# A change to a kernel

A Trainium2 kernel in raw Bass. Each change is traced through the code before it is run; then its result is given, and at the end why.

## The inputs

From the reference program:

~~~python
kernel_name = 'mk_adaln_ffn_d2_seqx_r8_b864f3'
~~~

The reference program's inputs, by name, type and shape:

~~~text
x: float32 [32, 128, 128]
cond_1024: float32 [32, 128]
L0_cond_W_z: float32 [128, 128]
L0_cond_U_z: float32 [128, 128]
L0_cond_C_z: float32 [128, 128]
L0_cond_b_z: float32 [128]
L0_cond_W_r: float32 [128, 128]
L0_cond_U_r: float32 [128, 128]
L0_cond_C_r: float32 [128, 128]
L0_cond_b_r: float32 [128]
L0_cond_W: float32 [128, 128]
L0_cond_U: float32 [128, 128]
L0_cond_C: float32 [128, 128]
L0_cond_b: float32 [128]
L0_ffn_rW: float32 [128, 8]
L0_ffn_rb: float32 [8]
L0_ffn_W1: float32 [8, 128, 512]
L0_ffn_b1: float32 [8, 512]
L0_ffn_W2: float32 [8, 512, 128]
L0_ffn_b2: float32 [8, 128]
L0_ffn_sW1: float32 [2, 128, 512]
L0_ffn_sb1: float32 [2, 512]
L0_ffn_sW2: float32 [2, 512, 128]
L0_ffn_sb2: float32 [2, 128]
L1_cond_Wq1: float32 [128, 128]
L1_cond_bq1: float32 [128]
L1_cond_Wq2: float32 [128, 128]
L1_cond_bq2: float32 [128]
L1_cond_Wk1: float32 [128, 128]
L1_cond_bk1: float32 [128]
L1_cond_Wk2: float32 [128, 128]
L1_cond_bk2: float32 [128]
L1_cond_Wv: float32 [256, 128]
L1_cond_bv: float32 [128]
L1_cond_alpha: float32 []
L1_ffn_wg: float32 [128, 8]
L1_ffn_fc1_w: float32 [8, 512, 128]
L1_ffn_fc1_b: float32 [8, 512]
L1_ffn_fc2_w: float32 [8, 512, 128]
L1_ffn_fc2_b: float32 [8, 128]
L1_ffn_ln_gamma: float32 [128]
L1_ffn_ln_beta: float32 [128]
~~~

## The kernel

This version passes the check below. Parts that the changes do not touch are left out, as marked.

~~~python
from contextlib import ExitStack
import numpy as np
import concourse.bass as bass
from concourse import mybir
F32 = mybir.dt.float32
F32R = mybir.dt.float32r
U32 = mybir.dt.uint32
ALU = mybir.AluOpType
ACT = mybir.ActivationFunctionType
AX = mybir.AxisListType
P = 128
B, T = 32, 128
N = B * T
# ... lines 14 to 18 left out
TOPK = 2
STEPS = 8
CH = STEPS * B
NCH = N // CH
CT = CH // P
# ... lines 24 to 34 left out
def atleast(eng, sem, value):
    if isinstance(value, int) and value <= 0:
        return
    eng.wait_ge(sem, value)
DENSE = (0, 1, NCH - 1)
GROUPS = ((2, 9), (9, NCH - 1))
SPARSE = tuple(range(GROUPS[0][0], GROUPS[1][1]))
# ... lines 42 to 47 left out
MOE_ROWS = E * sum(REG)
# ... lines 49 to 65 left out
def job_units(first, last):
    return [("m", j, hb) for j in range(first, last) for hb in range(HB)]
# ... lines 68 to 72 left out
def stretches(c):
# ... lines 74 to 77 left out
    if c < NCH - 1:
        return [(shared_units(c - 1) + job_units(JOBS_UPTO[c], JOBS_UPTO[c + 1]), 2, 16)]
    return [(job_units(JOBS_UPTO[c], JOBS_UPTO[c + 1]), 0, 16)]
LAST_UNITS = job_units(NJG, NJ) + shared_units(NCH - 2) + shared_units(NCH - 1) + dense_units(NCH - 1)
class Slots:
    def __init__(self):
        self.scan, self.first, self.chunk_half = {}, {}, {}
        self.units, self.first_slot, self.unit_half = [], [], []
        s = 0
        for c in range(NCH):
# ... lines 88 to 94 left out
                for k in range(max(1, len(in_half[hf]))):
                    if in_half[hf]:
                        self.place(s, in_half[hf][k], hf if c <= 9 else len(self.units))
                    s += 1
        for k, u in enumerate(LAST_UNITS):
            self.chunk_half[s] = (NCH, k)
            self.place(s, u, k)
            s += 1
        self.second = {}
        nxt, at = 0, 0
        while nxt < len(self.units):
            if self.first_slot[nxt] + BEHIND <= at:
                self.second[at] = nxt
                nxt += 1
            at += 1
        self.n = at + 8
        second_slot = {u: t for t, u in self.second.items()}
        self.sums, self.sum_of = [], {}
        for u, (kind, a, q) in enumerate(self.units):
            if kind != "s" and q % HB == 0 or q == 0:
                self.sums.append((kind, a, q // HB if kind == "d" else 0))
            self.sum_of[u] = len(self.sums) - 1
        self.sum_ends = {second_slot[u] + 1: self.sum_of[u] for u in range(len(self.units)) if self.is_last(u)}
        self.cols, self.back = {}, {}
        self.job_first = {a: u for u, (kind, a, q) in enumerate(self.units) if kind == "m" and q == 0}
        for j, u in self.job_first.items():
            self.cols[self.first_slot[u] - 4] = j
            self.back[second_slot[u + HB - 1] + 3] = j
        self.mix = {}
        start = self.slot_of(NCH, 0)
        for c in SPARSE:
            k = c - GROUPS[group_of(c)][0]
            self.mix[start + (95 + 7 * k if group_of(c) else 18 + 8 * k)] = c
        self.n = max(self.n, max(self.mix) + 4)
    def place(self, s, u, half):
        self.unit_half.append(half)
        self.first[s] = len(self.units)
        self.units.append(u)
        self.first_slot.append(s)
    def slot_of(self, c, hf):
        return next(s for s, x in self.chunk_half.items() if x == (c, hf))
    def is_last(self, u):
        kind, a, q = self.units[u]
        return q == NSH * HB - 1 if kind == "s" else q % HB == HB - 1
    def is_first(self, u):
        kind, a, q = self.units[u]
        return q == 0 if kind == "s" else q % HB == 0
PLAN = Slots()
# ... lines 143 to 149 stand in the diff
    for s in range(PLAN.n):
        if s in PLAN.cols:
            out.append(("t", PLAN.cols[s]))
        if s in PLAN.first:
            out.append(("u", PLAN.first[s]))
    return out
W1_TURNS = w1_turns()
W1_TURN = {x: v for v, x in enumerate(W1_TURNS)}
def events(s):
    return PLAN.chunk_half.get(s, (None, None))
def sessions():
    out = [("x", 0), ("cond", 0)]
    for s in range(PLAN.n):
        c, hf = events(s)
        if c is not None:
            if c == 0 and hf == 2:
                out.append(("vec", 0))
            if c >= 1 and hf == 1:
                out.append(("gates", c - 1))
            if c - 1 in SPARSE and hf == 3:
                out.append(("rows", c - 1))
            if c - 1 in SPARSE and hf == 6:
                out.append(("rank", c - 1))
            if c - 1 in DENSE and hf == 6:
                out.append(("wt", c - 1))
            if c < NCH - 1 and hf == 9:
                out.append(("x", c + 1))
        if s - 1 in PLAN.mix:
            out.append(("mix", PLAN.mix[s - 1]))
    return out
SESSIONS = sessions()
BEFORE = {x: SESSIONS[i - 1] for i, x in enumerate(SESSIONS) if i}
PIECES = [(e, k) for e in range(NE0) for k in range(2)]
PIECE_AT = {(0, 3): 0, (0, 5): 1, (0, 8): 2, (0, 12): 3} | {(1 + i // 4, (2, 4, 6, 8)[i % 4]): 4 + i for i in range(16)}
PIECE_LOW_AT = {(c, hf + 1): i for (c, hf), i in PIECE_AT.items()}
TABLE_AT = {(b, 8 + k): (g, k) for g, (a, b) in enumerate(GROUPS) for k in range(8)} | {(b + 1, k): (g, 8 + k) for g, (a, b) in enumerate(GROUPS) for k in range(4)}
NSCAN, NSMALL = 13 * 16, 10 * 16
SETUP_DVE = 12
A1_DVE = 7
GATE_DELTA, GATE_MASKS, GATE_STEPS = CT + 1, 4 + 2 * CT, 6 + 2 * CT
RANK_STEPS, TABLE_STEPS, OUT_STEPS = 4, 18, 18
def build(nc, d, out):
    with ExitStack() as ctx:
        def sb(name, shape, dt=F32):
            return ctx.enter_context(nc.sbuf_tensor(name, shape, dt))
        def sem(name):
            return ctx.enter_context(nc.semaphore(name))
        bank = [ctx.enter_context(nc.psum_tensor(f"bank{i}", [P, 512], F32)) for i in range(8)]
        w_dram = nc.dram_tensor("w_dram", (len(DENSE), E, CH), F32, kind="Internal").ap()
        moe_rows = nc.dram_tensor("moe_rows", (MOE_ROWS, P), F32, kind="Internal").ap()
        moe_out = [nc.dram_tensor(f"moe_out{g}", (OUT_ROWS[g], P), F32, kind="Internal").ap() for g in range(2)]
        slots = nc.dram_tensor("slot_rows", (SLOT_ROWS, ROWW), F32, kind="Internal").ap()
        results = nc.dram_tensor("result_rows", (TOPK * N, P), F32, kind="Internal").ap()
# ... lines 203 to 230 left out
        def dispatch(gp, last_slot, g):
            gp.wait_ge(hid_ready, g + 1)
            gp.wait_ge(pos_ready, g + 1)
            for k in range(GRP * TOPK):
                i = g * GRP * TOPK + k
                gp.indirect_dma_start(out=slots, out_offset=bass.IndirectOffsetOnAxis(ap=posi[:, i:i + 1], axis=0),
                                      in_=hid_rows[:, i // TOPK, :], in_offset=None,
                                      bounds_check=last_slot, oob_is_err=False).then_inc(sent_rows, 16)
# ... lines 239 to 250 left out
def phase_scan(nc, d, m):
# ... lines 252 to 254 left out
    w_dram, slots, results, moe_rows, moe_out = m["w_dram"], m["slots"], m["results"], m["moe_rows"], m["moe_out"]
    alph, s1, a1, e1, a1_pe, a1_dve = (m[k] for k in ("alph", "s1", "a1", "e1", "a1_pe", "a1_dve"))
    BF16 = mybir.dt.bfloat16
    with ExitStack() as ctx:
# ... lines 259 to 292 left out
        pw = sb("pw", [P, NCH * CT * 2])
# ... lines 294 to 307 left out
        pos_all = sb("pos_all", [P, len(SPARSE) * CT * 2], U32)
        out_all = sb("out_all", [P, len(SPARSE) * CT * 2], U32)
# ... lines 310 to 330 left out
        hrow = [raw[0][:, i * CH:(i + 1) * CH] for i in range(2)]
# ... lines 332 to 345 left out
        zt_ready = sem("zt_ready"); zeros_ready = sem("zeros_ready"); filled = sem("filled"); const_ready = sem("const_ready")
# ... lines 347 to 350 left out
        h1_done = sem("h1_done0"); hidden_done = sem("hidden_done"); hi_ready = sem("hi_ready"); lo_done = sem("lo_done0")
        l2_done = sem("l2_done"); y_read = sem("y_read")
# ... lines 353 to 357 left out
        hrow_acc = sem("hrow_acc"); hrow_ready = sem("hrow_ready"); rank_acc = sem("rank_acc0"); rank_step = sem("rank_step"); rank_seen = sem("rank_seen")
        place_ready = sem("place_ready"); table_step = sem("table_step"); table_ready = sem("table_ready"); tiles_ready = sem("tiles_ready")
        sent_h = [sem(f"sent_h{i}") for i in range(2)]
# ... lines 361 to 373 left out
        def gf(u):
            return half(g_f[u % 2], u // 2 % 2)
        def ghi(u):
            return half(g_hi[u % 4], u // 4 % 2)
# ... lines 378 to 389 left out
        def of_chunk(a, c, w):
            k = c - GROUPS[group_of(c)][0] if c in SPARSE else 0
# ... lines 392 to 396 left out
        def weights_of(u, layer):
            kind, a, q = PLAN.units[u]
            hb = q % HB
            if kind == "m" and JOBS[a][1] == "d":
                k = DYN_JOBS.index(a) % 2
# ... lines 402 to 406 left out
        def h1_bias(u):
# ... lines 408 to 412 left out
            if JOBS[a][1] == "d":
                return db[DYN_JOBS.index(a) % 4][:, q:q + 1]
# ... lines 415 to 418 left out
        def small_bank_free(eng, what, c):
# ... lines 420 to 430 left out
            elif kind == "rows":
                eng.wait_ge(hrow_ready, SPARSE.index(b) + 1)
            elif kind == "rank":
                eng.wait_ge(rank_seen, SPARSE.index(b) + 1)
            elif kind == "wt":
                eng.wait_ge(wT_ready, DENSE.index(b) + 1)
            else:
                eng.wait_ge(mixed, SPARSE.index(b) + 1)
        with nc.Block() as block:
            @block.sync
            def _(sp):
# ... lines 442 to 445 left out
                def fill():
                    sp.wait_ge(zeros_ready, 1)
                    for g in range(2):
                        regions = moe_rows[GROUP_AT[g]:GROUP_AT[g] + E * REG[g], :].rearrange("(e r) c -> e r c", e=E)
                        sp.dma_start(regions[:, 0:CH, :].rearrange("e (p n) c -> p e (n c)", p=P), zeros.unsqueeze(1).broadcast_to([P, E, CT * P])).then_inc(filled, 16)
# ... lines 451 to 493 left out
                def tile_in(j):
                    g, kind, i = JOBS[j]
                    if j in (0, NJG):
                        for k in range(2):
                            sp.wait_ge(sent_h[k], 16 * TOPK * CT * sum(c % 2 == k for c in SPARSE if group_of(c) <= g))
# ... lines 499 to 505 left out
                    src = moe_rows[row:row + CH, :] if kind == "s" else moe_rows[bass.ds(row, CH), :]
                    sp.dma_start(xr[j % 2].rearrange("p (n c) -> p n c", c=P), src.rearrange("(n p) c -> p n c", p=P)).then_inc(rows_in[j % 2], 16)
                    if kind == "d":
                        t = DYN_JOBS.index(j)
# ... lines 510 to 514 left out
                        sp.dma_start(dw1_hi[t % 2][:].bitcast(F32), w_hi[:, bass.ds(e * (2 * H) + NSH * 2 * H, H)].bitcast(F32)).then_inc(dw1_in[t % 2], 16)
                        sp.dma_start(dw1_lo[t % 2][:].bitcast(F32), w_lo[:, bass.ds(e * (2 * H) + NSH * 2 * H, H)].bitcast(F32)).then_inc(dw1_in[t % 2], 16)
                        sp.dma_start(db[t % 4][:], bias5[:, bass.ds(e * (HB + 1), HB + 1)]).then_inc(db_in[t % 4], 16)
                def tile_second(j):
                    g, kind, i = JOBS[j]
                    if kind == "d":
                        t = DYN_JOBS.index(j)
                        if t == 1:
                            sp.wait_ge(filled, 32)
                        if t >= 2:
                            sp.wait_ge(l2_done, PLAN.job_first[DYN_JOBS[t - 2]] + HB)
                        e = sp.value_load(tile_e[g][0:1, i:i + 1], min_val=0, max_val=E - 1)
                        sp.dma_start(dw2_hi[t % 2][:].bitcast(F32), w_hi[:, bass.ds(e * (2 * H) + NSH * 2 * H + H, H)].bitcast(F32)).then_inc(dw2_in[t % 2], 16)
                        sp.dma_start(dw2_lo[t % 2][:].bitcast(F32), w_lo[:, bass.ds(e * (2 * H) + NSH * 2 * H + H, H)].bitcast(F32)).then_inc(dw2_in[t % 2], 16)
                def tile_out(j):
                    sp.wait_ge(yrow_ready, j + 1)
                    g, kind, i = JOBS[j]
                    row = (i if kind == "s" else E + i) * CH
                    sp.dma_start(moe_out[g][row:row + CH, :].rearrange("(n p) c -> p n c", p=P), yrow[j % 2].rearrange("p (n c) -> p n c", c=P)).then_inc(y_stored[j % 2], 16)
                def weights_row(c):
                    k = DENSE.index(c)
                    sp.wait_ge(wT_ready, k + 1)
                    sp.dma_start(w_dram[k], wT[:]).then_inc(w_out, 16)
                    sp.wait_ge(w_out, (k + 1) * 16)
                    sp.wait_ge(w_lo_dve, (4, 8, 2 * NE0)[k])
                    if k == 2:
                        sp.wait_ge(x1_dense, 1)
                    sp.dma_start(wb[k], w_dram[k].rearrange("e n -> (e n)").rearrange("(a n) -> a n", a=1).broadcast_to([P, E * CH])).then_inc(wb_ready[k], 16)
                def attention_weights():
                    for dst, src in ((raw[0][:, 0:P], d["L1_cond_Wq2"]), (raw[0][:, P:2 * P], d["L1_cond_Wk2"]),
                                     (raw[0][:, 2 * P:3 * P], d["L1_cond_Wv"][P:2 * P, :]), (m["wv1"][:], d["L1_cond_Wv"][0:P, :]),
                                     (m["bvc"][:], d["L1_cond_bv"].rearrange("(p a) -> p a", a=1)),
                                     (m["beta_b"][:], d["L1_ffn_ln_beta"].rearrange("(a p) -> a p", a=1).broadcast_to([P, P])),
                                     (m["wg"][:], d["L1_ffn_wg"])):
                        sp.dma_start(dst, src).then_inc(m["att_in"], 16)
                next_x(2)
                weights_row(0)
                next_x(3)
                weights_row(1)
                for n in range(4, 7):
                    next_x(n)
                spare_slots()
                for n in range(7, 10):
                    next_x(n)
                sp.wait_ge(w_lo_dve, 2 * NE0)
                sp.wait_ge(bias5_ready, 2)
                k = 0
                for c in range(9, NCH + 1):
                    if c + 1 < NCH:
                        next_x(c + 1)
                    upto = NJ + 4 if c == NCH else sum(1 for j, u in PLAN.job_first.items() if PLAN.first_slot[u] < PLAN.slot_of(c + 1, 0))
                    while k < upto:
                        if k == 0:
                            tile_in(0)
                            tile_in(1)
                        if 0 < k and k + 1 < NJ:
                            tile_in(k + 1)
                        if k < NJ:
                            tile_second(k)
                        if k >= 4:
                            tile_out(k - 4)
                        if k == NJG + 2:
                            weights_row(NCH - 1)
                        k += 1
# ... lines 579 to 584 stand in the diff
                                 pattern=[[-1, P]], channel_multiplier=1).then_inc(ident_ready, 1)
                gp.iota(iota8[:], pattern=[[1, E]], base=0, channel_multiplier=0, allow_small_or_imprecise_dtypes=True).then_inc(ident_ready, 1)
                gp.memset(zeros, 0.0).then_inc(zeros_ready, 1)
                gp.memset(lowtri[:], 1.0).then_inc(const_ready, 1)
                gp.wait_ge(const_ready, 1)
                gp.affine_select(out=lowtri[:], in_=lowtri[:], compare_op=ALU.is_ge, fill=0.0, base=0, pattern=[[1, P]],
                                 channel_multiplier=-1).then_inc(const_ready, 1)
                gp.iota(steps_k[:], pattern=[[CH, GMAX - 1]], base=CH, channel_multiplier=0, allow_small_or_imprecise_dtypes=True).then_inc(const_ready, 1)
# ... lines 593 to 610 stand in the diff
                        done = (NJG, NJ)[g]
                        gp.wait_ge(y_stored[0], 16 * ((done + 1) // 2))
                        gp.wait_ge(y_stored[1], 16 * (done // 2))
                        gp.wait_ge(table_ready, OUT_STEPS * (g + 1))
                    atleast(gp, mix_acc, n - 1)
                    for k in range(CT):
                        for q in range(TOPK):
                            i = (n * CT + k) * TOPK + q
                            o = k * TOPK + q
                            gp.indirect_dma_start(out=yg[n % 2][:, o * P:(o + 1) * P], out_offset=None, in_=moe_out[g],
                                                  in_offset=bass.IndirectOffsetOnAxis(ap=out_all[:, i:i + 1], axis=0),
                                                  bounds_check=last_out[g], oob_is_err=False).then_inc(yg_in[n % 2], 16)
                gp.wait_ge(a1_dve, 5)
# ... lines 624 to 631 stand in the diff
            @block.tensor
            def _(pe):
                def turn_x(n):
                    pe.wait_ge(x_in, 16 * CT * (n + 1))
                    if n:
                        small_bank_free(pe, "x", n)
                    for k in range(CT):
                        t = pe.transpose(xt_cols[:, k * P:(k + 1) * P], xrows[:, k * P:(k + 1) * P], ident[:])
                    t.then_inc(xt_acc, 1)
                def prefill(n, q):
                    pe.wait_ge(x_split, 2 * n + 2)
                    dst = (half(bank[1], 0), half(bank[0], 0), half(bank[1], 1))[q].rearrange("p (s c) -> p s c", s=STEPS)
                    mm3(pe, dst, wx_hi[:, q * P:(q + 1) * P], wx_lo[:, q * P:(q + 1) * P],
                        x_hi[:].rearrange("p (s b) -> p s b", b=B), x_lo[:].rearrange("p (s b) -> p s b", b=B), q != 2, False)
                    for v in (vb_hi, vb_lo):
                        b_ = v[:, q * B:(q + 1) * B].unsqueeze(1).broadcast_to([P, STEPS, B])
                        t = pe.matmul(dst, identr[:], b_, start=False, stop=False, skip_group_check=True)
                    t.then_inc(prefilled, 1)
                def scan_half(n, hf):
                    c, t = n // STEPS, n % STEPS
                    ts = slice(t * B, (t + 1) * B)
                    last = h[c % 2][:, (t - 1) * B:t * B] if t else h[1 - c % 2][:, CH - B:CH]
                    if hf == 0:
                        pe.wait_ge(h_ready, n + 1)
                        pe.matmul(half(bank[0], 0)[:, ts], uh[:, P:2 * P], last, start=False, stop=False, skip_group_check=True).then_inc(r_acc, 1)
                        if t == 0:
                            prefill(c, 0)
                            prefill(c, 2)
                        pe.matmul(half(bank[1], 0)[:, ts], uh[:, 0:P], last, start=False, stop=False, skip_group_check=True).then_inc(z_acc, 1)
                    else:
                        pe.wait_ge(rh_ready, n + 1)
                        pe.wait_ge(z_tanh, n + 1)
                        pe.matmul(half(bank[1], 1)[:, ts], uh[:, 2 * P:3 * P], rh[:], start=False, stop=False, skip_group_check=True).then_inc(hh_acc, 1)
                        if t == STEPS - 1 and c + 1 < NCH:
                            prefill(c + 1, 1)
                def w1_free(turn):
                    if turn >= 3:
                        kind, i = W1_TURNS[turn - 3]
                        if kind == "u":
                            pe.wait_ge(hidden_done, HIDDEN_DONE[i])
                        else:
                            pe.wait_ge(cols_ready, 2 * i + 2)
                def turn_rows(j):
                    turn = W1_TURN[("t", j)]
                    pe.wait_ge(rows_in[j % 2], 16 * (j // 2 + 1))
                    w1_free(turn)
                    for k in range(CT):
                        t = pe.transpose(w1_bank(turn)[:, k * P:(k + 1) * P], xr[j % 2][:, k * P:(k + 1) * P], ident[:])
                    t.then_inc(cols_acc, 1)
                def first_layer(u):
                    kind, a, q = PLAN.units[u]
                    turn = W1_TURN[("u", u)]
                    if kind == "m":
                        x_h, x_l = xs_hi[a % 2], xs_lo[a % 2]
                        if q == 0:
                            pe.wait_ge(cols_ready, 2 * a + 2)
                            if is_dynamic(u):
                                t = DYN_JOBS.index(a)
# ... lines 690 to 703 left out
                def second_layer(u):
                    n = PLAN.sum_of[u]
                    if PLAN.is_first(u):
# ... lines 707 to 714 left out
                        if is_dynamic(u):
                            t = DYN_JOBS.index(PLAN.units[u][1])
# ... lines 717 to 719 left out
                    mm3(pe, y_bank(n, 0), w_h, w_l, ghi(u), glo(u), PLAN.is_first(u), PLAN.is_last(u)).then_inc(l2_done, 1)
# ... lines 721 to 746 left out
                def turn_weights(c):
                    pe.wait_ge(wt_ready, DENSE.index(c) + 1)
# ... lines 749 to 752 left out
                def turn_mix(c):
                    n = SPARSE.index(c)
# ... lines 755 to 770 left out
                for s in range(PLAN.n):
# ... lines 772 to 775 left out
                    if s in PLAN.first:
                        first_layer(PLAN.first[s])
# ... lines 778 to 781 left out
                    c, hf = events(s)
                    if c is not None:
# ... lines 784 to 793 left out
                        if c - 1 in SPARSE and hf == 3:
                            turn_h(c - 1)
                        if c - 1 in SPARSE and hf == 6:
# ... lines 797 to 799 left out
                        if c < NCH - 1 and hf == 9:
# ... lines 801 to 804 left out
            def _(act):
# ... lines 806 to 849 left out
                def rows_of_h(c):
                    act.wait_ge(hrow_acc, SPARSE.index(c) + 1)
                    atleast(act, sent_h[c % 2], 16 * TOPK * CT * sum(b % 2 == c % 2 for b in SPARSE if b < c))
                    act.activation(hrow[c % 2], xt_cols, ACT.Copy).then_inc(hrow_ready, 1)
                def hidden(u):
# ... lines 855 to 857 left out
                    if is_dynamic(u) and PLAN.is_first(u):
                        t = DYN_JOBS.index(PLAN.units[u][1])
                        act.wait_ge(db_in[t % 4], 16 * (t // 4 + 1))
                    act.activation(gf(u), src, ACT.Gelu, bias=h1_bias(u), scale=0.5).then_inc(hidden_done, 1)
                    if hi_on_act(u):
                        atleast(act, l2_done, u - 7)
                        act.activation(ghi(u), src, ACT.Gelu, bias=h1_bias(u), scale=0.5).then_inc(hidden_done, 1)
                def tile_sum(n):
# ... lines 866 to 869 left out
                    b_ = db[DYN_JOBS.index(j) % 4][:, HB:HB + 1] if is_dynamic(u) else vecT[:, R_B2 + JOBS[j][2]:R_B2 + JOBS[j][2] + 1]
                    act.wait_ge(l2_done, u + HB)
                    atleast(act, back_acc, j - 1)
                    act.activation(yT[j % 2], y_bank(n, 0), ACT.Identity, bias=b_).then_inc(yT_ready, 1)
                for s in range(PLAN.n):
                    if s in PLAN.scan:
                        scan_half(*PLAN.scan[s])
                    c, hf = events(s)
                    if (c, hf) in PIECE_AT:
                        split_weights(PIECE_AT[(c, hf)])
                    if s - 1 in PLAN.first:
                        hidden(PLAN.first[s - 1])
                    if s in PLAN.sum_ends:
                        tile_sum(PLAN.sum_ends[s])
                    if c is not None:
                        if c == 0 and hf == 4:
                            keep_x(0)
                        if c < NCH - 1 and hf == 12:
# ... lines 888 to 891 left out
                        if c - 1 in SPARSE and hf == 4:
                            rows_of_h(c - 1)
                        if c - 1 in DENSE and hf == 7:
                            act.wait_ge(wT_acc, DENSE.index(c - 1) + 1)
                            atleast(act, w_out, 16 * DENSE.index(c - 1))
                            act.activation(wT[:], small_bank[0:E, 0:CH], ACT.Copy).then_inc(wT_ready, 1)
            @block.vector
            def _(dve):
# ... lines 900 to 917 left out
                def a1_scores():
                    dve.wait_ge(a1_pe, 1)
                    dve.tensor_tensor(q1, bank[5][0:B, 0:P], bq1, ALU.add).then_inc(a1_dve, 1)
                    dve.tensor_tensor(k1, bank[5][0:B, P:2 * P], bk1, ALU.add).then_inc(a1_dve, 1)
                    dve.wait_ge(a1_dve, 2)
                    dve.tensor_tensor_reduce(out=e1[:], in0=q1, in1=k1, scale=1.0, scalar=0.0, op0=ALU.mult, op1=ALU.add,
                                             accum_out=s1[:, 0:1]).then_inc(a1_dve, 1)
                    dve.wait_ge(a1_dve, 3)
                    dve.tensor_scalar(a1[:], s1[:, 0:1].broadcast_to([B, P]), SCALE, None, ALU.mult).then_inc(a1_dve, 1)
                    dve.wait_ge(a1_dve, 4)
                    dve.tensor_reduce(s1[:, 1:2], a1[:], AX.X, ALU.max, negate=True).then_inc(a1_dve, 1)
                def scan_half(n, hf):
                    c, t = n // STEPS, n % STEPS
                    last = h[c % 2][:, (t - 1) * B:t * B] if t else h[1 - c % 2][:, CH - B:CH]
                    if hf == 0:
                        dve.wait_ge(r_tanh, n + 1)
                        dve.scalar_tensor_tensor(out=rh[:], in0=tr[:], scalar=1.0, in1=last, op0=ALU.add, op1=ALU.mult).then_inc(rh_ready, 1)
                        dve.wait_ge(z_tanh, n + 1)
                        dve.scalar_tensor_tensor(out=kept[:], in0=tz[:], scalar=-1.0, in1=last, op0=ALU.add, op1=ALU.mult).then_inc(kept_ready, 1)
                    else:
                        dve.wait_ge(hh_tanh, n + 1)
                        dve.scalar_tensor_tensor(out=zhh[:], in0=tz[:], scalar=1.0, in1=hh[:], op0=ALU.add, op1=ALU.mult).then_inc(zhh_ready, 1)
                        dve.wait_ge(zhh_ready, n + 1)
                        dve.wait_ge(kept_ready, n + 1)
                        dve.scalar_tensor_tensor(out=h[c % 2][:, t * B:(t + 1) * B], in0=kept[:], scalar=-0.5, in1=zhh[:], op0=ALU.mult, op1=ALU.add).then_inc(h_ready, 1)
                def split_weights(i):
                    e, k = PIECES[i]
                    dve.wait_ge(w_hi_act, i + 1)
                    o = slice((2 * e + k) * H, (2 * e + k + 1) * H)
                    dve.tensor_tensor(w_lo[:, o], loaded(e)[:, k * H:(k + 1) * H], w_hi[:, o], ALU.subtract).then_inc(w_lo_dve, 1)
                def split_h(c, part):
                    hi, lo = columns_of(c)
                    if part == 0:
                        dve.wait_ge(h_ready, STEPS * (c + 1) + 1)
                        if c >= 4:
                            dve.wait_ge(h1_done, last_unit("s", c - 2) + 1)
                        dve.tensor_copy(hi[:], h[c % 2][:]).then_inc(h_split, 1)
                    else:
                        dve.wait_ge(h_split, 2 * c + 1)
                        dve.tensor_tensor(lo[:], h[c % 2][:], hi[:], ALU.subtract).then_inc(h_split, 1)
                def columns(j):
                    src = w1_bank(W1_TURN[("t", j)])
                    dve.wait_ge(cols_acc, j + 1)
                    dve.wait_ge(h1_done, PLAN.job_first[j - 2] + HB if j >= 2 else max(last_unit("s", j), last_unit("d", j)) + 1)
                    dve.tensor_copy(xs_hi[j % 2][:], src).then_inc(cols_ready, 1)
                    dve.wait_ge(cols_ready, 2 * j + 1)
                    dve.tensor_tensor(xs_lo[j % 2][:], src, xs_hi[j % 2][:], ALU.subtract).then_inc(cols_ready, 1)
                def low_part(u):
# ... lines 966 to 972 stand in the diff
                    kind, c, e = PLAN.sums[n]
                    if kind == "m":
                        return
                    u = max(v for v in PLAN.sum_of if PLAN.sum_of[v] == n)
                    dve.wait_ge(l2_done, u + 1)
                    mine = xT[:, c * CH:(c + 1) * CH]
                    seen = sum(x[0] != "m" for x in PLAN.sums[:n])
                    atleast(dve, y_read, seen)
                    if kind == "s":
                        dve.wait_ge(x_kept, c + 1)
                        dve.scalar_tensor_tensor(out=mine, in0=y_bank(n, 0), scalar=0.5, in1=mine, op0=ALU.mult, op1=ALU.add).then_inc(y_read, 1)
                        return
                    n_d = DENSE.index(c)
                    if e == 0:
                        dve.wait_ge(wb_ready[n_d], 16)
                    k = e % 2
                    dve.scalar_tensor_tensor(out=tmp[k], in0=y_bank(n, 0), scalar=vecT[:, R_B2 + e:R_B2 + e + 1],
                                             in1=wb[n_d][:, e * CH:(e + 1) * CH], op0=ALU.add, op1=ALU.mult).then_inc(y_read, 1)
                    dve.wait_ge(y_read, seen + 1)
                    atleast(dve, dense_added, (E - 1) * n_d + e)
                    if e < E - 1:
                        dve.tensor_tensor(mine, mine, tmp[k], ALU.add).then_inc(dense_added, 1)
                def rows_back(j):
                    n = PLAN.sum_of[PLAN.job_first[j]]
                    dve.wait_ge(back_acc, j + 1)
                    atleast(dve, y_stored[j % 2], 16 * (j // 2))
                    dve.tensor_copy(yrow[j % 2], y_bank(n, 1)).then_inc(yrow_ready, 1)
                def gate_scores(c):
                    dve.wait_ge(gate_acc, c + 1)
                    for_k = small_bank[:, 0:CT * E].rearrange("p (k e) -> p k e", e=E)
                    dve.scalar_tensor_tensor(out=v3(lg, E), in0=for_k, scalar=0.5, in1=rbb[:].unsqueeze(1).broadcast_to([P, CT, E]),
                                             op0=ALU.mult, op1=ALU.add).then_inc(lg_ready, 1)
                    dve.wait_ge(lg_ready, c + 1)
                    for k in range(CT):
                        dve.max(mx[:, k * 8:(k + 1) * 8], lg[:, k * E:(k + 1) * E]).then_inc(gate_step, 1)
                def gate_second(c):
                    dve.wait_ge(gate_step, GATE_STEPS * c + CT)
                    dve.tensor_tensor(dlt[:].unsqueeze(2), v3(mx, 8)[:, :, 0:1], v3(mx, 8)[:, :, 1:2], ALU.subtract).then_inc(gate_step, 1)
                    for k in range(CT):
                        dve.max_index(ix[:, k * 8:(k + 1) * 8], mx[:, k * 8:(k + 1) * 8], lg[:, k * E:(k + 1) * E]).then_inc(gate_step, 1)
                def gate_masks(c):
                    n = GATE_STEPS * c
                    dve.wait_ge(gate_step, n + 1 + 2 * CT)
                    ixf, mask = of_chunk(ixfs, c, CT * 2), of_chunk(masks, c, CT * 2 * E)
                    dve.tensor_scalar(v3(ixf, 2), v3(ix, 8)[:, :, 0:2], 1.0, None, ALU.mult).then_inc(gate_step, 1)
                    dve.wait_ge(gate_step, n + 2 + 2 * CT)
                    dve.tensor_tensor(v3(mask, E), iota8[:].unsqueeze(1).broadcast_to([P, 2 * CT, E]), ixf.unsqueeze(2).broadcast_to([P, 2 * CT, E]), ALU.is_equal).then_inc(gate_step, 1)
                    dve.wait_ge(gate_step, n + 3 + 2 * CT)
                    m4 = mask.rearrange("p (k q e) -> p k q e", q=2, e=E)
                    dve.tensor_tensor(v3(mask_b, E), m4[:, :, 0, :], m4[:, :, 1, :], ALU.add).then_inc(gate_step, 1)
                def gate_b(c):
# ... lines 1024 to 1028 left out
                    if c in SPARSE:
# ... lines 1030 to 1033 left out
                    dve.wait_ge(dense_step, DENSE.index(c) + 1)
                    atleast(dve, wT_acc, DENSE.index(c))
                    m4 = sel[:].rearrange("p (k q e) -> p k q e", q=2, e=E)
                    dve.tensor_tensor(v3(wt, E), m4[:, :, 0, :], m4[:, :, 1, :], ALU.add).then_inc(wt_ready, 1)
                def places(c, part):
                    g, at = group_of(c), SPARSE.index(c)
# ... lines 1040 to 1053 left out
                    else:
# ... lines 1055 to 1059 left out
                        dve.tensor_scalar(pos_all[:, at * CT * 2:(at + 1) * CT * 2], posf[:], float(GROUP_AT[g] - 1), None, ALU.add).then_inc(place_ready, 1)
                def tables(g, part):
# ... lines 1062 to 1068 left out
                    if part == 0:
                        dve.wait_ge(rank_seen, SPARSE.index(GROUPS[g][1] - 1) + 1)
# ... lines 1071 to 1107 left out
                def outputs(g, part):
                    n, M = OUT_STEPS * g, (GROUPS[g][1] - GROUPS[g][0]) * CT * 2
                    count, extra, excl, adj, first = run[g][:], ext[0][:, E:2 * E], later[:, E:2 * E], later[:, 2 * E:3 * E], later[:, 3 * E:4 * E]
# ... lines 1111 to 1114 left out
                    if part == 0:
                        dve.tensor_tensor(excl, ext[3][:, E:2 * E], extra, ALU.subtract).then_inc(table_ready, 1)
                        dve.tensor_scalar(first, extra, float(CH), None, ALU.mult).then_inc(table_ready, 1)
                        after(2)
                        dve.scalar_tensor_tensor(out=excl, in0=excl, scalar=float(E - 1), in1=iota8[:], op0=ALU.add, op1=ALU.subtract).then_inc(table_ready, 1)
                        dve.scalar_tensor_tensor(out=adj, in0=first, scalar=float(CH), in1=count, op0=ALU.add, op1=ALU.subtract).then_inc(table_ready, 1)
# ... lines 1121 to 1124 left out
                    if 2 <= part < 5:
                        k = 6 + 2 * (part - 2)
                        after(k)
                        dve.tensor_tensor(mask_d3, mask3, (excl, adj, first)[part - 2].unsqueeze(1).broadcast_to([P, M, E]), ALU.mult).then_inc(table_ready, 1)
                        after(k + 1)
                        dve.tensor_reduce(fars[part - 2], mask_d3, AX.X, ALU.add).then_inc(table_ready, 1)
                    if part == 5:
# ... lines 1132 to 1140 left out
                        o = SPARSE.index(GROUPS[g][0]) * CT * 2
                        dve.scalar_tensor_tensor(out=out_all[:, o:o + M], in0=fars[0], scalar=-1.0, in1=rank_, op0=ALU.add, op1=ALU.add).then_inc(table_ready, 1)
                def weigh(c):
                    n = SPARSE.index(c)
                    dve.wait_ge(yg_in[n % 2], 16 * CT * TOPK * (n // 2 + 1))
                    for k in range(CT):
                        i = (c * CT + k) * TOPK
                        y0, y1 = (yg[n % 2][:, (k * TOPK + q) * P:(k * TOPK + q + 1) * P] for q in range(2))
                        dve.tensor_scalar(y0, y0, pw[:, i:i + 1], None, ALU.mult).then_inc(weigh_step, 1)
                    dve.wait_ge(weigh_step, CT * (n + 1))
                    for k in range(CT):
                        i = (c * CT + k) * TOPK
                        y0, y1 = (yg[n % 2][:, (k * TOPK + q) * P:(k * TOPK + q + 1) * P] for q in range(2))
                        t = dve.scalar_tensor_tensor(out=y0, in0=y1, scalar=pw[:, i + 1:i + 2], in1=y0, op0=ALU.mult, op1=ALU.add)
                    t.then_inc(weighed, 1)
                def finish(c, part, done, k):
                    dve.tensor_tensor(x1T_tb[:, c * STEPS:(c + 1) * STEPS, :], xT[:, c * CH:(c + 1) * CH].rearrange("p (t b) -> p t b", b=B),
                                      part.rearrange("p (t b) -> p t b", b=B), ALU.add).then_inc(done, k)
                dve.memset(h[1][:, CH - B:CH], 0.0).then_inc(h_ready, 1)
                split_x(0, 0)
                split_x(0, 1)
                dve.wait_ge(setup_pe, 1)
                dve.tensor_copy(condT[:], small_bank[:, 0:B]).then_inc(setup_dve, 1)
                dve.tensor_copy(bcol[:], small_bank[:, B:B + 3]).then_inc(setup_dve, 1)
                dve.tensor_scalar(uh[:, 0:2 * P], uh[:, 0:2 * P], 0.5, None, ALU.mult).then_inc(setup_dve, 1)
                dve.tensor_scalar(uh[:, 2 * P:3 * P], uh[:, 2 * P:3 * P], 0.25, None, ALU.mult).then_inc(setup_dve, 1)
                dve.tensor_copy(wx_hi[:], wx).then_inc(setup_dve, 1)
                dve.wait_ge(ident_ready, 3)
                dve.tensor_copy(identr[:], ident[:]).then_inc(setup_dve, 1)
                dve.wait_ge(setup_dve, 6)
                dve.tensor_tensor(wx_lo[:], wx, wx_hi[:], ALU.subtract).then_inc(setup_dve, 1)
                dve.wait_ge(setup_pe, 2)
                for g in range(3):
                    dve.tensor_scalar(vb[:, g * B:(g + 1) * B], bank[4][:, g * B:(g + 1) * B], bcol[:, g:g + 1], None, ALU.add).then_inc(setup_dve, 1)
                dve.wait_ge(setup_dve, 10)
                dve.tensor_copy(vb_hi[:], vb[:]).then_inc(setup_dve, 1)
                dve.wait_ge(setup_dve, 11)
                dve.tensor_tensor(vb_lo[:], vb[:], vb_hi[:], ALU.subtract).then_inc(setup_dve, 1)
                for g in range(2):
                    dve.memset(run[g][:], 0.0).then_inc(run_zero, 1)
                for i in range(4):
                    dve.memset(ext[i][:, 0:E], 0.0).then_inc(run_zero, 1)
                dve.wait_ge(const_ready, 2)
                dve.tensor_copy(lowtri_b[:], lowtri[:]).then_inc(run_zero, 1)
                dve.tensor_scalar(ones_b[:], lowtri[:], 0.0, 1.0, ALU.mult, ALU.add).then_inc(run_zero, 1)
                for s in range(PLAN.n):
                    if s in PLAN.scan:
                        scan_half(*PLAN.scan[s])
                    c, hf = events(s)
                    if (c, hf) in PIECE_LOW_AT:
                        split_weights(PIECE_LOW_AT[(c, hf)])
                    if c is not None and c >= 1 and hf < 2:
# ... lines 1193 to 1200 stand in the diff
                        if kind == "d" and e == E - 1:
                            dve.wait_ge(dense_added, (E - 1) * (DENSE.index(a) + 1))
                            dve.wait_ge(w_lo_dve, 2 * NE0)
                            finish(a, tmp[(E - 1) % 2], x1_dense, 1)
                    if s - 1 in PLAN.back:
                        rows_back(PLAN.back[s - 1])
                    if c is not None:
                        if c == 0 and hf == 3:
                            vectors()
                        if c == 0 and hf == 7:
                            a1_scores()
                        if c >= 1 and hf == 2:
                            gate_scores(c - 1)
                        if c >= 1 and hf == 3:
                            gate_second(c - 1)
                        if c >= 1 and hf == 4:
                            gate_masks(c - 1)
                        if c >= 1 and hf == 5:
                            gate_b(c - 1)
                        if c - 1 in SPARSE and hf in (7, 9):
                            places(c - 1, hf > 7)
                        if (c, hf) in TABLE_AT:
                            g, part = TABLE_AT[(c, hf)]
                            tables(g, part) if part < 6 else outputs(g, part - 6)
                        if c < NCH - 1 and hf in (10, 11):
                            split_x(c + 1, hf - 10)
                    if s in PLAN.mix:
                        weigh(PLAN.mix[s])
                    if s - 2 in PLAN.mix:
                        k = PLAN.mix[s - 2]
                        dve.wait_ge(mix_acc, SPARSE.index(k) + 1)
                        dve.wait_ge(y_read, SHARED_SEEN[k])
                        finish(k, small_bank[:, 0:CH], mixed, 1)
def phase_attention(nc, d, m):
    bank, ident, identr, vecT = m["bank"], m["ident"], m["identr"], m["vecT"]
    condT, xT, x1T, wide, alphaT, iota8 = (m[k] for k in ("condT", "xT", "x1T", "wide", "alphaT", "iota8"))
    w_hi, w_lo, raw = m["w_hi"], m["w_lo"], m["raw"]
    gates_all, firsts, starts_u, beta_b = m["gates_all"], m["firsts"], m["starts_u"], m["beta_b"]
    alph, s1, a1, e1, a1_pe, a1_dve, a1_act, wv1, bvc, wg, att_in = (m[k] for k in ("alph", "s1", "a1", "e1", "a1_pe", "a1_dve", "a1_act", "wv1", "bvc", "wg", "att_in"))
    dispatch, hid_ready, pos_ready, posi, wts_in = (m[k] for k in ("dispatch", "hid_ready", "pos_ready", "posi", "wts_in"))
    x1rows = xT
    hid3 = wide[:].rearrange("p (b c) -> p b c", c=ROWW)
    GT = GRP * P
    TE = TOPK * E
    ME = GRP * TE
    VW = P + E
    BF16 = mybir.dt.bfloat16
    with ExitStack() as ctx:
# ... lines 1249 to 1615 left out
def phase_experts_norm(nc, d, m, out):
# ... lines 1617 to 1628 left out
    with ExitStack() as ctx:
# ... lines 1630 to 1691 left out
        with nc.Block() as block:
            @block.sync
            def _(sp):
                for e in range(E):
# ... lines 1696 to 1707 left out
                    for t1, done in ((TILES[0][1], head_in[q]), (ST, rows_in[q])):
                        sp.dma_start(rows[q].rearrange("p (n c) -> p n c", c=ROWW)[:, t0:t1, :],
                                     slots[bass.ds(start + (2 * CAP * e + t0 * P), (t1 - t0) * P), :].rearrange("(n p) c -> p n c", p=P)).then_inc(done, 16)
# ... lines 1711 to 1721 left out
            def _(gp):
# ... lines 1723 to 1726 left out
                def send(e, q, s):
# ... lines 1728 to 1731 left out
                    for j in range(t0, t0 + nt):
                        gp.indirect_dma_start(out=results, out_offset=bass.IndirectOffsetOnAxis(ap=dest[q][:, j:j + 1], axis=0),
                                              in_=yrow[q][:, j * P:(j + 1) * P], in_offset=None,
                                              bounds_check=last_result, oob_is_err=False).then_inc(sent[q], 16)
# ... lines 1736 to 1746 left out
            def _(pe):
# ... lines 1748 to 1764 left out
                def first(e, q, u):
# ... lines 1766 to 1792 left out
                def turn(e, q, pair, more):
                    for u in range(NU):
                        first(e, q, u)
# ... lines 1796 to 1882 left out
            def _(dve):
                def biases(e, q):
                    atleast(dve, yT_ready, NY * (e - 1))
                    atleast(dve, silu_done, 2 * NU * (e - 1))
                    dve.tensor_scalar(b1c[q][:, 0:HB], vecT[:, bass.ds(R_FB1 + HB * e, HB)], 1.0, None, ALU.mult)
                    dve.tensor_scalar(b1c[q][:, HB:HB + 1], vecT[:, bass.ds(R_FB2 + e, 1)], 1.0, None, ALU.mult).then_inc(bias_ready, 1)
                def destinations(e, q, half):
# ... lines 1890 to 1894 left out
                    dve.tensor_scalar(second[:], slot_no[:], firsts[:, bass.ds(e, 1)], float(N), ALU.is_ge, ALU.mult).then_inc(dest_step, 1)
# ... lines 1896 to 2017 left out
~~~

## The check

Each version is built for the chip and then run in the instruction-level simulator with its race detector on. The run must end, and the outputs must be finite and agree with the reference within bounds. A version can fail by a data race, a semaphore race, a deadlock, NaN or inf, wrong values, a read of memory that it has not written, or a refusal by the build. The simulator fills memory that was never written with NaN and refuses most reads of bytes that still belong to an earlier tile.

## Change 1, to the kernel above

~~~diff
--- before.py
+++ after.py
@@ -143,7 +143,7 @@
 NU0 = len(PLAN.units)
 SHARED_SEEN = [sum(x[0] != "m" for x in PLAN.sums[:PLAN.sums.index(("s", c, 0)) + 1]) for c in range(NCH)]
 def hi_on_act(u):
-    return PLAN.unit_half[u] >= 0
+    return PLAN.first_slot[u] >= PLAN.slot_of(NCH, 0)
 HIDDEN_DONE = [sum(2 if hi_on_act(v) else 1 for v in range(u + 1)) for u in range(NU0)]
 def w1_turns():
     out = []
@@ -579,6 +579,10 @@
                 attention_weights()
             @block.gpsimd
             def _(gp):
+                def high_part(u):
+                    gp.wait_ge(hidden_done, HIDDEN_DONE[u])
+                    atleast(gp, l2_done, u - 7)
+                    gp.tensor_copy(ghi(u), gf(u)).then_inc(hi_ready, 1)
                 gp.memset(ident[:], 0.0).then_inc(ident_ready, 1)
                 gp.wait_ge(ident_ready, 1)
                 gp.affine_select(out=ident[:], in_=ident[:], compare_op=ALU.not_equal, fill=1.0, base=0,
@@ -593,18 +597,17 @@
                 gp.iota(tiles_j[:], pattern=[[1, DYN[0]]], base=0, channel_multiplier=0, allow_small_or_imprecise_dtypes=True).then_inc(const_ready, 1)
                 last_row = gp.to_reg(MOE_ROWS - 1)
                 last_out = [gp.to_reg(OUT_ROWS[g] - 1) for g in range(2)]
-                def spread(c):
-                    n = SPARSE.index(c)
-                    gp.wait_ge(hrow_ready, n + 1)
-                    gp.wait_ge(place_ready, n + 1)
-                    if n == 0:
-                        gp.wait_ge(filled, 32)
-                    for k in range(CT):
-                        for q in range(TOPK):
-                            i = (n * CT + k) * TOPK + q
-                            gp.indirect_dma_start(out=moe_rows, out_offset=bass.IndirectOffsetOnAxis(ap=pos_all[:, i:i + 1], axis=0),
-                                                  in_=hrow[c % 2][:, k * P:(k + 1) * P], in_offset=None,
-                                                  bounds_check=last_row, oob_is_err=False).then_inc(sent_h[c % 2], 16)
+                def spread(c, o):
+                    n, k, q = SPARSE.index(c), o // TOPK, o % TOPK
+                    if o == 0:
+                        gp.wait_ge(hrow_ready, n + 1)
+                        gp.wait_ge(place_ready, n + 1)
+                        if n == 0:
+                            gp.wait_ge(filled, 32)
+                    i = (n * CT + k) * TOPK + q
+                    gp.indirect_dma_start(out=moe_rows, out_offset=bass.IndirectOffsetOnAxis(ap=pos_all[:, i:i + 1], axis=0),
+                                          in_=hrow[c % 2][:, k * P:(k + 1) * P], in_offset=None,
+                                          bounds_check=last_row, oob_is_err=False).then_inc(sent_h[c % 2], 16)
                 def gather(c):
                     n, g = SPARSE.index(c), group_of(c)
                     if c == GROUPS[g][0]:
@@ -624,8 +627,15 @@
                 gp.memset(zt, 0.0).then_inc(zt_ready, 1)
                 gp.wait_ge(zt_ready, 1)
                 gp.memset(zt.rearrange("p (n c) -> p n c", c=ROWW)[:, :, P:ROWW], FAR).then_inc(zt_ready, 1)
-                for c in SPARSE:
-                    spread(c)
+                for s in range(PLAN.slot_of(NCH, 0) + 2):
+                    if s - 1 in PLAN.first and not hi_on_act(PLAN.first[s - 1]):
+                        high_part(PLAN.first[s - 1])
+                    c, hf = events(s)
+                    if c is not None and c < NCH - 1 and c - 1 in SPARSE and 10 <= hf < 10 + CT * TOPK:
+                        spread(c - 1, hf - 10)
+                    if c == NCH - 1 and hf == 10:
+                        for o in range(CT * TOPK):
+                            spread(c - 1, o)
                 gp.wait_ge(zeroed, 16 * 2 * E)
                 for c in SPARSE:
                     gather(c)
@@ -966,7 +976,6 @@
                     dve.wait_ge(hidden_done, HIDDEN_DONE[u])
                     atleast(dve, l2_done, u - 7)
                     if not hi_on_act(u):
-                        dve.tensor_copy(ghi(u), gf(u)).then_inc(hi_ready, 1)
                         dve.wait_ge(hi_ready, sum(not hi_on_act(v) for v in range(u + 1)))
                     dve.tensor_tensor(glo(u), gf(u), ghi(u), ALU.subtract).then_inc(lo_done, 1)
                 def summed(n):
@@ -1193,8 +1202,8 @@
                         split_h(c - 1, hf)
                     if s - 1 in PLAN.cols:
                         columns(PLAN.cols[s - 1])
-                    if s - 2 in PLAN.first:
-                        low_part(PLAN.first[s - 2])
+                    if s - 3 in PLAN.first:
+                        low_part(PLAN.first[s - 3])
                     if s in PLAN.sum_ends:
                         summed(PLAN.sum_ends[s])
                         kind, a, e = PLAN.sums[PLAN.sum_ends[s]]
~~~

### Trace

1. Hunks in order.
 - `hi_on_act(u)`: `unit_half[u] >= 0` becomes `first_slot[u] >= slot_of(NCH, 0)`. This feeds `HIDDEN_DONE`, ACT `hidden` and DVE `low_part`.
 - GpSimd gains `high_part(u)`: waits `hidden_done` and `l2_done`, reads `gf(u)`, writes `ghi(u)`, increments `hi_ready`.
 - `spread(c)` becomes `spread(c, o)`, one indirect DMA per call. It touches `hrow`, `pos_all`, `moe_rows` and `sent_h`.
 - The GpSimd loop over `SPARSE` becomes a slot loop up to `slot_of(NCH, 0) + 1`, mixing `high_part` and `spread`.
 - DVE `low_part` loses its `tensor_copy(ghi(u), gf(u))` and its `hi_ready` increment, keeping the wait.
 - DVE issues `low_part` at `s - 3` instead of `s - 2`.

2. Predicate and counts. The old predicate sees numbers that are all at least 0, so every unit took the ACT path and `HIDDEN_DONE[u] = 2(u+1)`. Now units before the tail contribute 1 each and tail units contribute 2. ACT matches: one increment from the `gf` activation, and a second only under `if hi_on_act(u)`. Unit 0 gives 1, a middle unit gives u+1, and the first tail unit adds 2. `w1_free` waits `HIDDEN_DONE[i]`, so it follows the same table. `LAST_UNITS` are placed last, so the non-ACT units form a prefix and counts stay monotone.

3. Coverage of `hi_ready`. Does each non-ACT unit get exactly one copy, in order? Such a unit has `first_slot <= slot_of(NCH,0) - 1`, and its copy is issued at s = first_slot + 1, at most `slot_of(NCH,0)`. The range ends one slot later, so the last unit is included. At s = `slot_of(NCH,0) + 1`, unit s-1 is a tail unit and the `not hi_on_act` test skips it. DVE waits `sum(not hi_on_act(v) for v in range(u + 1))`, which is u+1 on the prefix. With the DVE increment removed, GpSimd is the only printed producer. Counts agree.

4. `gf(u)` has four places: `g_f[u % 2]` and half `u // 2 % 2`. The copy waits `HIDDEN_DONE[u]`, so ACT's write is complete. Can ACT overwrite for u+4 while GpSimd still reads? DVE's subtraction waits `hi_ready`, and `lo_done` follows it. A `lo_done` wait before reuse therefore covers the GpSimd read too. ACT's reuse wait is in lines 855-857, left out. DVE `low_part` was already a late reader of `gf(u)`, so that wait must cover it, and the GpSimd read ends before that reader starts.

5. `ghi(u)` has eight places. The previous tenant is u-8, read by PE's second layer. `atleast(gp, l2_done, u - 7)` means u-7 second layers are complete, unit u-8 included. DVE's read of the old value precedes its `lo_done`, hence PE's use, hence `l2_done`. At the tail, ACT writes `ghi(u)` over a place GpSimd wrote for u-8. ACT's own `l2_done >= u-7` closes that by the chain copy, `hi_ready`, `lo_done`, `l2_done`. For PE's read of the new value, the wait lies in left-out lines 717-719; PE also needs `glo(u)`, whose producer runs after `hi_ready`.

6. Legality of the copy. The Trainium skill's PSUM page bars GpSimd from PSUM. `gf` and `ghi` are halves of `g_f` and `g_hi`, whose declarations are left out. The eight 2 KiB banks are the `bank` list, and these names are built separately for DVE and PE use; `ghi` is a matmul operand, which PE reads from SBUF. `gf` is not printed as a bank, so nothing shows it in PSUM. `tensor_copy` is a GpSimd operation. Each core copies its own 16 partitions and the readers wait on a semaphore, so the warning in the skill's GPSIMD page about consecutive Pool instructions has no victim: consecutive copies use different places and no Pool instruction reads `ghi`.

7. Does GpSimd reach the loop in time? It first passes `gp.wait_ge(a1_dve, 5)`. The fifth increment is the `tensor_reduce` in `a1_scores`, at DVE chunk 0, half 7. The first hidden units need columns of chunk 0, split by `split_h(c - 1, hf)` at chunk 1, halves 0 and 1. So no `high_part` is needed before half 7 of chunk 0 and no cycle closes there. `a1_pe` is produced on a left-out PE line, but DVE depends on it as before.

8. Spread indexing. B=32 and STEPS=8 give CH=256, CT=2, NCH=16, with four DMAs per chunk. For c=3, halves 10 to 13, o=0..3 gives (k,q) = (0,0),(0,1),(1,0),(1,1): the old order. c=14 sends chunk 13. At c=15, half 10, all four DMAs of chunk 14 go out. Chunks 2 to 14 are each sent once, and `sent_h` totals are unchanged. The o==0 waits precede the other three on the same issuer.

9. Can a spread wait block copies that its producer needs? At (c,10) GpSimd waits `hrow_ready` from ACT at (c,4) and `place_ready` from DVE at (c,9). DVE at slot s9 needs `low_part` for units with first_slot at most s9-3, copied by GpSimd at s9-2 or earlier. ACT at half 4 likewise needs only older units. `filled` needs SP's fill, whose `zeros_ready` comes from the GpSimd prelude. No cycle.

10. Consumers of spread. ACT `rows_of_h(c)` at (c+1,4) waits for chunk c-2, sent at (c-1,10..13): earlier. `tile_in(0)` waits for chunks 2 to 8; chunk 8 finishes issuing at (9,13). Does PE need job 0's rows before then? `JOBS_UPTO` is left out. A job in chunk 10 follows `shared_units(9)`, which start at half 2, so its `cols` slot lies beyond (9,13). A job early enough in chunk 9 would be the danger, but its rows depend on places only made at (9,9). For group 1, job `NJG` opens `LAST_UNITS`, so its transpose is at `slot_of(16,0) - 4`. All four DMAs of chunk 14 are issued at (15,10), which explains the special branch.

11. `sent_h` ambiguity: can chunk 10 satisfy group 0's even-chunk wait of 16·4·4 = 256 early? Spread of chunk 10 waits `hrow_ready`, which follows ACT's wait for 256. Closed.

12. Later `low_part`. PE's second layer is at first_slot + `BEHIND` or later; `BEHIND` is left out. With `BEHIND` = 2, PE would wait at first+2 for a `low_part` that DVE issues only after the scan of first+3, a hang. With 3 or more, DVE's slot first+3 needs only PE work up to that slot's scan. `summed` at second+1 needs `BEHIND` of at least 2, and `low_part` precedes it in the slot. The eight-deep `ghi` ring suits a larger distance. ACT `hidden(u)` with one unit per slot comes at u+1, while `low_part(u-4)` is at u-1, so a four-deep `gf` ring does not stall circularly. The last `low_part` is within `PLAN.n`, since that is at least the last second slot plus 8.

13. After the loop GpSimd gathers. `weigh` runs at tail slots from start+18, so nothing inside the loop needs a gather. `hrow` shares `raw[0]` with `attention_weights`, but `tile_in(NJG)` has already waited for all sends on SP.

14. Weighing: values are the same Gelu rounded into `ghi`, with the remainder computed from that same `ghi`. No printed line shows a fault. The riskiest new access is the GpSimd read of `gf(u)` and write of `ghi(u)`, closed by DVE's `hi_ready` wait before `lo_done` and by `l2_done >= u-7`. The residual risk is a hang if the unseen `BEHIND` or job placement is too tight. The forecast is a pass.

Verdict before the run: it passes the check (chance of passing: 79 in 100).

### Result

The version passed the check. It also gave the right result on a Trainium2 chip.

## Why change 1 passed

A near version deadlocked:

~~~text
DeadlockException: Deadlock detected!
simulate(): machine quiescent with 7 timeline(s) still parked — deadlock:
  Core 0: SP waits for PL, PL waits for ACT, ACT waits for PE, PE waits for SP.
  Core 0: SP is stuck at I-1057 (EventSemaphore, just before kernel.py:507): sent_h0 (Sem191) is 432 and must be >= 448. PL I-2781 (DMACopy, kernel.py:608) would add 16, but comes 2 instructions after I-2779, where PL is stuck.
  Core 0: PL is stuck at I-2779 (EventSemaphore, just before kernel.py:585): hidden_done (Sem151) is 256 and must be >= 257. ACT I-9561 (Activation, kernel.py:868) would add 1, but comes 2 instructions after I-9557, where ACT is stuck; 251 more instructions would add to it.
[cut]
~~~

From that version to this one:

~~~diff
--- before.py
+++ after.py
@@ -632,6 +632,9 @@
                         high_part(PLAN.first[s - 1])
                     c, hf = events(s)
-                    if c is not None and c < NCH and c - 1 in SPARSE and 10 <= hf < 10 + CT * TOPK:
+                    if c is not None and c < NCH - 1 and c - 1 in SPARSE and 10 <= hf < 10 + CT * TOPK:
                         spread(c - 1, hf - 10)
+                    if c == NCH - 1 and hf == 10:
+                        for o in range(CT * TOPK):
+                            spread(c - 1, o)
                 gp.wait_ge(zeroed, 16 * 2 * E)
                 for c in SPARSE:
~~~

The fragile place is GpSimd's program order, where the new copies share one queue with the spreads. `high_part` begins with `gp.wait_ge(hidden_done, HIDDEN_DONE[u])`, so every spread behind it also waits for PE and ACT.

SP's `tile_in(NJG)` waits for all sends. For even chunks 2 to 14 that is 7 × 4 × 16 = 448.

The near version sent chunk 14 at chunk 15's halves 10 to 13. Its message shows `sent_h0` at 432, or 27 DMAs, so only the fourth DMA was missing. I-2781 stood behind I-2779, which wanted `hidden_done` 257, the value for unit 256.

PE waited for SP, as the message says, but its printed part does not name the instructions. Likely it is `turn_rows(NJG)` on `rows_in`, issued at `slot_of(NCH, 0) - 4` ahead of that slot's unit, as `w1_turns` orders "t" before "u".

`if c == NCH - 1 and hf == 10:` issues all four DMAs before any copy from that late stretch. The copies already passed there belong to units ahead of the transpose, so they need nothing from job `NJG`.

The rule comes from the code and the message: a queue stuck at a wait issues nothing behind it.

For the data, `high_part` waits for unit u-8's second layer, and DVE subtracts only after `hi_ready`.

The trace in hindsight. The forecast was right. Step 10 decided it: job `NJG`'s transpose lies at `slot_of(16,0) - 4`, and all chunk 14 sends are issued at (15,10). It did not spell out the loop through `high_part` that a later send would close; the near run supplies that.



Steps 4, 5, 10 and 12 leaned on left-out lines: ACT's reuse wait, PE's wait on `glo`, `JOBS_UPTO` and `BEHIND`. Step 6 inferred that `gf` lies in SBUF. The simulator pass settles these for the check, `BEHIND` and the job placement included. The chip run gave the right result, which supports the placement of `gf` but does not prove every ordering there.

To carry over. When waiting compute is interleaved with DMA issue on one in-order queue, find the last DMA each consumer needs and check that no wait ahead of it depends on that consumer, especially in the final iteration where the consumer comes soonest.
